# A change to a kernel

A Trainium2 kernel in raw Bass. Each change is traced through the code before it is run; then its result is given, and at the end why.

## The inputs

The reference program's inputs, by name, type and shape:

~~~text
dense_ctx: float32 [1024, 16]
ids: int32 [1024, 32]
tbl_0: float32 [12500, 16]
tbl_1: float32 [125000, 16]
tbl_2: float32 [12500, 16]
tbl_3: float32 [12500, 16]
tbl_4: float32 [1000, 16]
tbl_5: float32 [1250, 16]
tbl_6: float32 [1250, 16]
tbl_7: float32 [1250, 16]
tbl_8: float32 [125000, 16]
tbl_9: float32 [1250, 16]
tbl_10: float32 [1250, 16]
tbl_11: float32 [1250, 16]
tbl_12: float32 [1000, 16]
tbl_13: float32 [1000, 16]
tbl_14: float32 [12500, 16]
tbl_15: float32 [1000, 16]
tbl_16: float32 [1000, 16]
tbl_17: float32 [125000, 16]
tbl_18: float32 [1000, 16]
tbl_19: float32 [1000, 16]
tbl_20: float32 [12500, 16]
tbl_21: float32 [12500, 16]
tbl_22: float32 [1250, 16]
tbl_23: float32 [1250, 16]
tbl_24: float32 [1000, 16]
tbl_25: float32 [12500, 16]
tbl_26: float32 [125000, 16]
tbl_27: float32 [12500, 16]
tbl_28: float32 [12500, 16]
tbl_29: float32 [1000, 16]
tbl_30: float32 [1000, 16]
tbl_31: float32 [125000, 16]
W_top1: float32 [208, 512]
b_top1: float32 [512]
W_top2: float32 [512, 256]
b_top2: float32 [256]
W_top3: float32 [256, 1]
L0_rec_W0: float32 [32, 32, 64]
L0_rec_W1: float32 [32, 64, 64]
L0_rec_W2: float32 [32, 64, 64]
~~~

## The kernel

This version passes the check below. Lines that stand in the diff are not repeated here, as marked.

~~~python
from contextlib import ExitStack
import concourse.bass as bass
from concourse import mybir
F32 = mybir.dt.float32
I32 = mybir.dt.int32
ALU = mybir.AluOpType
ACT = mybir.ActivationFunctionType
AX_X = mybir.AxisListType.X
P = 128
BATCH = 1024
FIELDS = 32
DIM = 16
HK = 64
LAYERS = 3
TILES = BATCH // P
PAIRS = 2 * TILES
D_CHUNK = 4
CHUNK = D_CHUNK * P
WIDE = 2 * CHUNK
ROWS = FIELDS * DIM
STEPS = FIELDS // 2
Q = P // FIELDS
# ... lines 23 to 39 stand in the diff
        def sb(name, shape, dt=F32):
            return ctx.enter_context(nc.sbuf_tensor(name, shape, dt))
        def psum(name, shape):
            return ctx.enter_context(nc.psum_tensor(name, shape, F32))
        def sem(name):
            return ctx.enter_context(nc.semaphore(name))
        x0_rows = nc.dram_tensor("x0_rows", (2, FIELDS, WIDE), F32, kind="Internal").ap()
        x0_wide = sb("x0_wide", [P, 6, BLOCK * WIDE])
        dve_ring = sb("dve_ring", [P, DVE_RING, WIDE])
        pool_ring = sb("pool_ring", [P, POOL_RING, WIDE])
        l0_ring = sb("l0_ring", [P, L0_RING, CHUNK])
        gathered = sb("gathered", [P, ROWS])
        repeated = sb("repeated", [P, WRAP * DIM])
        rotated = sb("rotated", [P, P * DIM])
        x0_rot = sb("x0_rot", [P, WIDE])
# ... lines 55 to 67 stand in the diff
        free0 = x0_wide[:, 0:2, :].rearrange("p a n -> p (a n)")
        free1 = x0_wide[:, 2:4, :].rearrange("p a n -> p (a n)")
        taken = [0]
# ... lines 71 to 84 stand in the diff
        weights = sem("weights")
        weights_b = sem("weights_b")
        w0_added = sem("w0_added")
        idx_loaded = sem("idx_loaded")
        rows_gathered = sem("rows_gathered")
        rows_spread = sem("rows_spread")
        turned_made = sem("turned_made")
        x0_rot_made = sem("x0_rot_made")
        squares_made = sem("squares_made")
        x0_staged = sem("x0_staged")
        x0_loaded = [sem(f"x0_loaded{i}") for i in range(6)]
        l0_made = sem("l0_made")
        l0_used = sem("l0_used")
        dve_made = sem("dve_made")
        dve_used = sem("dve_used")
        pool_made = sem("pool_made")
        pool_used = sem("pool_used")
        layer_done = [sem(f"layer_done{l}") for l in range(LAYERS)]
# ... lines 103 to 109 stand in the diff
        mlp_done = sem("mlp_done")
        h1_made = sem("h1_made")
        h2_made = sem("h2_made")
        y_made = sem("y_made")
        y_written = sem("y_written")
        def out_count(layer, p):
            if layer == 0:
                return 1 if isinstance(p, int) and p == 0 else 3 * p
            if isinstance(p, int) and p == PAIRS - 1:
                return 3 * p + (2 if layer == 1 else 3)
            return 3 * p + (2 if layer == 1 else 4)
        def block_slot(h, block):
            return 2 * h + block if block < 2 else 2 + block
        def block_loads(it, h, block):
            return 32 * (it + 1) if block < 2 else 32 * (2 * it + h + 1)
        def x0_step(h, t):
            return x0_wide[:, block_slot(h, t // BLOCK), (t % BLOCK) * WIDE:(t % BLOCK + 1) * WIDE]
        def iterations(eng, body):
            body(0)
            with eng.Fori(1, TILES - 2) as it:
                body(it)
            body(TILES - 2)
            body(TILES - 1)
        def there(it, ahead):
            return not isinstance(it, int) or it + ahead < TILES
        block = ctx.enter_context(nc.Block())
        @block.sync
        def _(sp):
            def load_idx(tile):
                sp.dma_start(idx[:], ids[bass.ts(tile, P), :]).then_inc(idx_loaded, 16)
            def stage(p, h):
                sp.wait_ge(x0_rot_made, 2 * p + 2)
                sp.dma_start(x0_rows[h], x0_rot[0:FIELDS, :]).then_inc(x0_staged, 16)
            def load_block(h, blk):
                slot = block_slot(h, blk)
                rows = x0_rows[h].rearrange("(t a) n -> a t n", a=2)
                for a in range(2):
# ... lines 147 to 157 stand in the diff
            sp.dma_start(w_sb[0][:], w1.rearrange("m h k -> (m h) k").rearrange("(t p) k -> p t k", p=P)).then_inc(weights, 16)
            sp.dma_start(w_sb[1][:], w2.rearrange("m h k -> (m h) k").rearrange("(t p) k -> p t k", p=P)).then_inc(weights, 16)
            sp.dma_start(w0b_sb[:], w0_ba).then_inc(weights_b, 16)
            sp.wait_ge(rows_gathered, 16 * FIELDS)
            load_idx(1)
            stage(0, 0)
            sp.wait_ge(x0_staged, 16)
            for blk in range(BLOCKS):
                load_block(0, blk)
            stage(1, 1)
            sp.wait_ge(x0_staged, 32)
            load_block(1, 0)
            load_block(1, 1)
# ... lines 171 to 206 stand in the diff
                for f in fields:
# ... lines 208 to 245 stand in the diff
            def spread_rows(tile):
                act.wait_ge(rows_gathered, 16 * FIELDS * (tile + 1))
                if not isinstance(tile, int) or tile > 0:
                    act.wait_ge(turned_made, 20 * tile)
                whole = repeated[:, 0:Q * ROWS].rearrange("p (q n) -> p q n", q=Q)
                nc.scalar.copy(whole, gathered[:].unsqueeze(1).broadcast_to([P, Q, ROWS])).then_inc(rows_spread, 1)
                nc.scalar.copy(repeated[:, Q * ROWS:], gathered[:, 0:(WRAP - P) * DIM]).then_inc(rows_spread, 1)
                act.wait_ge(rows_spread, 3 * tile + 2)
                flat = repeated[:]
                windows = bass.AP(flat.tensor, flat.offset, [list(flat.ap[0]), [DIM, Q], [1, ROWS]])
                nc.scalar.copy(rotated[:].rearrange("p (q n) -> p q n", q=Q), windows).then_inc(rows_spread, 1)
            def take_x0(p):
                for c in range(2):
                    act.wait_ge(turned_made, 10 * p + c + 1)
                    if c == 0 and (not isinstance(p, int) or p > 0):
                        act.wait_ge(l0_made, L0_UNITS * p)
                        act.wait_ge(x0_staged, 16 * p)
                        act.wait_ge(layer_done[0], p)
                    nc.scalar.copy(x0_rot[:, c * CHUNK:(c + 1) * CHUNK], turned[:, c, :]).then_inc(x0_rot_made, 1)
                act.wait_ge(x0_rot_made, 2 * p + 2)
                nc.scalar.activation(squares[:], x0_rot[0:FIELDS, :], ACT.Square).then_inc(squares_made, 1)
            def finish(layer, p, h, tile):
# ... lines 268 to 281 stand in the diff
            take_x0(1)
            def body(it):
# ... lines 284 to 289 stand in the diff
                            spread_rows(it + 1)
                    elif there(it, 1):
# ... lines 292 to 301 stand in the diff
                    for j in range(width // P):
                        bank = x_ps[done % 4 // 2][:, done % 2 * CHUNK:(done % 2 + 1) * CHUNK]
                        done += 1
                        act.wait_ge(mlp_done, done)
                        nc.scalar.activation(dst[:, j, n * HALF:(n + 1) * HALF], bank, ACT.Relu,
                                             bias=bias[:, j:j + 1]).then_inc(made, 1)
# ... lines 308 to 338 stand in the diff
                    n = L0_UNITS * p + u
                    if not isinstance(n, int) or n >= L0_RING:
                        dve.wait_ge(l0_used, n - L0_RING + 1)
                    c = u % 2
                    nc.vector.tensor_tensor(l0_ring[:, u % L0_RING, :], x0_rot[:, c * CHUNK:(c + 1) * CHUNK],
                                            turned[:, c, :], ALU.mult).then_inc(l0_made, 1)
            dve.wait_ge(weights, 80)
            dve.wait_ge(weights_b, 16)
            nc.vector.tensor_tensor(w0_sb[:, 0:SHIFT_TILES - 1, :], w0_sb[:, 0:SHIFT_TILES - 1, :],
                                    w0b_sb[:, 0:SHIFT_TILES - 1, :], ALU.add).then_inc(w0_added, 1)
            for q in range(1, Q):
# ... lines 350 to 367 stand in the diff
            rotated_v = rotated[:].rearrange("p (f d) -> p d f", d=DIM)
            def turn(rows, first, h, c):
                for i in range(D_CHUNK):
                    d = 2 * D_CHUNK * h + D_CHUNK * c + i
                    last = nc.tensor.transpose(turned[:, c, i * P:(i + 1) * P], rows[:, d, first:first + P],
                                               ident_sb[:])
                last.then_inc(turned_made, 1)
            def turn_rotated(p, h, tile):
                if h == 0:
                    pe.wait_ge(rows_spread, 3 * (tile + 1))
                for c in range(2):
                    if not isinstance(p, int) or p > 0:
                        pe.wait_ge(l0_made, L0_UNITS * p - 1 + c)
                    turn(rotated_v, 0, h, c)
            def turn_shifted(p, h, u):
                c, t = u % 2, u // 2
                if t == 0:
                    pe.wait_ge(x0_rot_made, 2 * p + c + 1)
                else:
                    pe.wait_ge(l0_made, L0_UNITS * p + u - 1)
                turn(repeated_v, Q * (t + 1), h, c)
            def l0_contract(p, h, u):
# ... lines 390 to 426 stand in the diff
                                                tile[:, c * CHUNK:(c + 1) * CHUNK],
# ... lines 428 to 480 stand in the diff
                pe.wait_ge(h1_made, H1 // P * (n + 1) if n else 8 - 4)
                for j in range(H2 // P):
                    bank = x_ps[done % 4 // 2][:, done % 2 * CHUNK:(done % 2 + 1) * CHUNK]
                    if done - 3 <= 8:
                        pe.wait_ge(h1_made, done - 3)
                    for c in range(H1 // P):
                        last = nc.tensor.matmul(bank, wt2[:, c, j * P:(j + 1) * P], h1[:, c, cols],
# ... lines 488 to 500 stand in the diff
    from concourse.bass_utils import run_bass_kernel_spmd
    w0 = np.asarray(inputs["L0_rec_W0"])
    q, m, t = np.meshgrid(np.arange(Q), np.arange(FIELDS), np.arange(SHIFT_TILES), indexing="ij")
    a = ((m + q) % FIELDS).reshape(P, SHIFT_TILES)
    b = ((m + Q * (t + 1)) % FIELDS).reshape(P, SHIFT_TILES)
    arrays = {"w0_ab": w0[a, b], "w0_ba": w0[b, a], "w0_diag": w0[np.arange(FIELDS), np.arange(FIELDS)],
              "ident": np.eye(P, dtype=np.float32)}
    for name in ("b_top1", "b_top2", "W_top3"):
        arrays[name] = np.asarray(inputs[name]).reshape(-1, P).T
    for name in ["dense_ctx", "ids", "W_top1", "W_top2", "L0_rec_W1", "L0_rec_W2"] + \
            [f"tbl_{f}" for f in range(FIELDS)]:
        arrays[name] = np.asarray(inputs[name])
    nc = bacc.Bacc("TRN2", target_bir_lowering=False, num_devices=1)
    ap, feed = {}, {}
    for name, value in arrays.items():
        feed[f"in_{name}"] = np.ascontiguousarray(value)
        ap[name] = nc.dram_tensor(f"in_{name}", value.shape, mybir.dt.from_np(value.dtype), kind="ExternalInput").ap()
    out = nc.dram_tensor("out_y", (BATCH, 1), F32, kind="ExternalOutput").ap()
    cin_tower(nc, ap["dense_ctx"], ap["ids"], [ap[f"tbl_{f}"] for f in range(FIELDS)], ap["W_top1"], ap["b_top1"],
              ap["W_top2"], ap["b_top2"], ap["W_top3"], ap["w0_ab"], ap["w0_ba"], ap["w0_diag"],
              ap["L0_rec_W1"], ap["L0_rec_W2"], ap["ident"], out)
    result = run_bass_kernel_spmd(nc, [feed], core_ids=[0])
    return result.results[0]["out_y"]
~~~

## The check

Each version is built for the chip and then run in the instruction-level simulator with its race detector on. The run must end, and the outputs must be finite and agree with the reference within bounds. A version can fail by a data race, a semaphore race, a deadlock, NaN or inf, wrong values, a read of memory that it has not written, or a refusal by the build. The simulator fills memory that was never written with NaN and refuses most reads of bytes that still belong to an earlier tile.

## Change 1, to the kernel above

~~~diff
--- before.py
+++ after.py
@@ -23,17 +23,33 @@
 SHIFT_TILES = 4
 L0_UNITS = 2 * SHIFT_TILES
 WRAP = P + Q * SHIFT_TILES
-POOL_STEPS = (3, 7, 11, 15)
-DVE_STEPS = tuple(t for t in range(STEPS) if t not in POOL_STEPS)
-N_DVE, N_POOL = len(DVE_STEPS), len(POOL_STEPS)
-DVE_RING, POOL_RING, L0_RING = 4, 2, 4
-Z_STEP = 6
+POOL_STEPS = {(0, 1): (3, 7, 11, 15), (0, 2): (3, 7, 11), (1, 1): (3, 7, 11, 15), (1, 2): (3, 7, 11)}
+POOL_STEPS_FIRST = {(0, 1): (), (0, 2): (), (1, 1): (7, 15), (1, 2): (5, 11)}
+PHASES = tuple(POOL_STEPS)
+DVE_RING, POOL_RING, L0_RING = 5, 2, 4
+GATHERS = {(0, 2): range(0, 4), (1, 1): range(4, 14), (1, 2): range(14, 24), (0, 1): range(24, FIELDS)}
+L0_EARLY = {4: (0, 1), 8: (2, 3)}
+L0_LATE = (4, 5, 6, 7)
 BLOCK = 4
 BLOCKS = STEPS // BLOCK
 H1, H2 = 512, 256
 HALF = 512
-def before(steps, block):
-    return sum(t < BLOCK * (block + 1) for t in steps)
+REST = HK + DIM
+MLP_LOADS = 16 * 6
+def pool_steps(it, h, layer):
+    first = isinstance(it, int) and it == 0
+    return (POOL_STEPS_FIRST if first else POOL_STEPS)[h, layer]
+def dve_steps(it, h, layer):
+    return tuple(t for t in range(STEPS) if t not in pool_steps(it, h, layer))
+def in_tile(steps, it, h, layer):
+    return sum(len(steps(it, *phase)) for phase in PHASES[:PHASES.index((h, layer))])
+def made_before(steps, it, h, layer):
+    whole = [sum(len(steps(i, *phase)) for phase in PHASES) for i in (0, 1)]
+    if isinstance(it, int) and it == 0:
+        return in_tile(steps, it, h, layer)
+    return whole[1] * (it - 1) + (whole[0] + in_tile(steps, it, h, layer))
+for _ring, _steps in ((DVE_RING, dve_steps), (POOL_RING, pool_steps)):
+    assert all(sum(len(_steps(i, *phase)) for phase in PHASES) % _ring == 0 for i in (0, 1))
 def cin_tower(nc, dense_ctx, ids, tables, w_top1, b_top1, w_top2, b_top2, w_top3,
               w0_ab, w0_ba, w0_diag, w1, w2, ident, out):
     with ExitStack() as ctx:
@@ -55,13 +71,16 @@
         squares = sb("squares", [FIELDS, WIDE])
         x_sb = [sb(f"x_sb{l}", [P, WIDE]) for l in range(2)]
         layer_out = sb("layer_out", [P, LAYERS, 2, CHUNK])
-        z = sb("z", [P, LAYERS, BATCH])
+        z_half = sb("z_half", [P, LAYERS, P])
+        z_low = sb("z_low", [HK, LAYERS, P])
+        features = sb("features", [P, 2, BATCH])
         w0_sb = sb("w0_sb", [P, SHIFT_TILES, HK])
         w0b_sb = sb("w0b_sb", [P, SHIFT_TILES, HK])
         w0d_sb = sb("w0d_sb", [FIELDS, HK])
         w_sb = [sb(f"w_sb{l}", [P, STEPS, HK]) for l in (1, 2)]
         ident_sb = sb("ident_sb", [P, P])
         idx = sb("idx", [P, FIELDS], I32)
+        dense = sb("dense", [P, TILES, DIM])
         acc = [psum(f"acc{i}", [P, CHUNK]) for i in range(2)]
         x_ps = [psum(f"x_ps{l}", [P, WIDE]) for l in range(2)]
         turned = psum("turned", [P, 2, CHUNK])
@@ -71,14 +90,11 @@
         def mlp(n, rows=P):
             taken[0] += n
             return free0[0:rows, taken[0] - n:taken[0]]
-        wt1 = mlp(LAYERS * H1).rearrange("p (l j) -> p l j", l=LAYERS)
-        wt1d = mlp(H1, DIM)
+        wt1 = mlp(2 * H1).rearrange("p (c j) -> p c j", c=2)
         wt2 = mlp(H1 // P * H2).rearrange("p (c j) -> p c j", j=H2)
         wt3 = mlp(H2 // P)
         b1 = mlp(H1 // P)
         b2 = mlp(H2 // P)
-        dense = mlp(TILES * DIM).rearrange("p (t f) -> p t f", f=DIM)
-        dense_t = mlp(BATCH, DIM)
         y_sb = mlp(BATCH, 1)
         h1 = free1[:, 0:H1 // P * BATCH].rearrange("p (c n) -> p c n", n=BATCH)
         h2 = free1[:, H1 // P * BATCH:(H1 + H2) // P * BATCH].rearrange("p (c n) -> p c n", n=BATCH)
@@ -103,7 +119,10 @@
         x_ps_made = [sem(f"x_ps_made{l}") for l in range(2)]
         x_sb_made = [sem(f"x_sb_made{l}") for l in range(2)]
         layer_out_made = sem("layer_out_made")
+        z_half_made = [sem(f"z_half_made{l}") for l in range(LAYERS)]
+        z_low_made = [sem(f"z_low_made{l}") for l in range(LAYERS)]
         z_made = [sem(f"z_made{l}") for l in range(LAYERS)]
+        dense_loaded = sem("dense_loaded")
         mlp_loaded = sem("mlp_loaded")
         dense_turned = sem("dense_turned")
         dense_made = sem("dense_made")
@@ -147,11 +166,15 @@
                     dst = x0_wide[a * HK:(a + 1) * HK, slot, :].rearrange("p (t n) -> p t n", n=WIDE)
                     src = rows[a, blk * BLOCK:(blk + 1) * BLOCK, :].unsqueeze(0).broadcast_to([HK, BLOCK, WIDE])
                     sp.dma_start(dst, src).then_inc(x0_loaded[slot], 16)
-            def block_read(p, blk):
-                sp.wait_ge(dve_made, 2 * N_DVE * p + N_DVE + before(DVE_STEPS, blk))
+            def block_read(it, h, blk):
+                def through(steps):
+                    return made_before(steps, it, h, 2) + sum(t < BLOCK * (blk + 1) for t in steps(it, h, 2))
+                sp.wait_ge(dve_made, through(dve_steps))
                 sp.nop(nofuse=True)
-                sp.wait_ge(pool_made, 2 * N_POOL * p + N_POOL + before(POOL_STEPS, blk))
+                if not isinstance(it, int) or through(pool_steps) > 0:
+                    sp.wait_ge(pool_made, through(pool_steps))
             load_idx(0)
+            sp.dma_start(dense[:], dense_ctx.rearrange("(t p) f -> p t f", p=P)).then_inc(dense_loaded, 16)
             sp.dma_start(ident_sb[:], ident).then_inc(weights, 16)
             sp.dma_start(w0_sb[:], w0_ab).then_inc(weights, 16)
             sp.dma_start(w0d_sb[:], w0_diag).then_inc(weights, 16)
@@ -171,36 +194,32 @@
             def body(it):
                 for h in range(2):
                     p = 2 * it + h
-                    if there(it, 1):
-                        stage(p + 2, h)
                     if h == 0 and there(it, 2):
                         sp.wait_ge(rows_gathered, 16 * FIELDS * (it + 2))
                         load_idx(it + 2)
+                    if there(it, 1):
+                        stage(p + 2, h)
                     if h == 0 or there(it, 1):
                         for blk in (2, 3):
-                            block_read(p, blk)
+                            block_read(it, h, blk)
                             load_block(1 - h, blk)
                     if there(it, 1):
                         for blk in (0, 1):
                             if blk == 0:
                                 sp.wait_ge(x0_staged, 16 * (p + 3))
                                 sp.nop(nofuse=True)
-                            block_read(p, blk)
+                            block_read(it, h, blk)
                             load_block(h, blk)
             iterations(sp, body)
-            for l in range(LAYERS):
-                for a in range(2):
-                    sp.dma_start(wt1[a * HK:(a + 1) * HK, l, :], w_top1[l * HK:(l + 1) * HK, :]).then_inc(mlp_loaded, 16)
-            sp.dma_start(wt1d, w_top1[LAYERS * HK:, :]).then_inc(mlp_loaded, 16)
+            sp.dma_start(wt1[:, 0, :], w_top1[0:P, :]).then_inc(mlp_loaded, 16)
+            sp.dma_start(wt1[0:REST, 1, :], w_top1[P:, :]).then_inc(mlp_loaded, 16)
             sp.dma_start(wt2, w_top2.rearrange("(c p) j -> p c j", p=P)).then_inc(mlp_loaded, 16)
             sp.dma_start(wt3, w_top3).then_inc(mlp_loaded, 16)
             sp.dma_start(b1, b_top1).then_inc(mlp_loaded, 16)
             sp.dma_start(b2, b_top2).then_inc(mlp_loaded, 16)
-            sp.dma_start(dense, dense_ctx.rearrange("(t p) f -> p t f", p=P)).then_inc(mlp_loaded, 16)
             sp.wait_ge(y_made, BATCH // HALF)
             sp.dma_start(out.rearrange("n a -> a n"), y_sb).then_inc(y_written, 16)
             sp.wait_ge(y_written, 16)
-        MLP_LOADS = 16 * (2 * LAYERS + 6)
         @block.gpsimd
         def _(pool):
             def gather(fields):
@@ -208,38 +227,42 @@
                     pool.indirect_dma_start(
                         gathered[:, f * DIM:(f + 1) * DIM], None, tables[f],
                         bass.IndirectOffsetOnAxis(ap=idx[:, f:f + 1], axis=0)).then_inc(rows_gathered, 16)
-            def products(it, h, layer):
+            def phase(it, h, layer):
                 p = 2 * it + h
-                for i, t in enumerate(POOL_STEPS):
-                    n = 2 * N_POOL * p + (layer - 1) * N_POOL + i
+                steps = pool_steps(it, h, layer)
+                first = isinstance(it, int) and it == 0
+                fields = list(GATHERS[h, layer])
+                if not there(it, 1 if (h, layer) == (0, 1) else 2) or (first and (h, layer) == (0, 1)):
+                    fields = []
+                late = (h, layer) == (0, 2)
+                for i, t in enumerate(steps):
+                    n = made_before(pool_steps, it, h, layer) + i
                     if i == 0:
                         pool.wait_ge(x_sb_made[layer - 1], 4 * p + 4)
                     if layer == 1:
                         pool.wait_ge(x0_loaded[block_slot(h, t // BLOCK)], block_loads(it, h, t // BLOCK))
                     if not isinstance(n, int) or n >= POOL_RING:
                         pool.wait_ge(pool_used, n - POOL_RING + 1)
-                    slot = ((layer - 1) * N_POOL + i) % POOL_RING
+                    slot = (in_tile(pool_steps, it, h, layer) + i) % POOL_RING
                     nc.gpsimd.tensor_tensor(pool_ring[:, slot, :], x0_step(h, t), x_sb[layer - 1][:],
                                             ALU.mult).then_inc(pool_made, 1)
+                    if not late:
+                        share = -(-len(fields) // (len(steps) - i))
+                        gather(fields[:share])
+                        fields = fields[share:]
+                if fields and late:
+                    pool.wait_ge(idx_loaded, 16 * (it + 3))
+                    pool.wait_ge(rows_spread, 3 * (it + 1) + 2)
+                    pool.nop(nofuse=True)
+                gather(fields)
             pool.wait_ge(idx_loaded, 16)
             gather(range(FIELDS))
             pool.wait_ge(idx_loaded, 32)
             pool.wait_ge(rows_spread, 2)
             gather(range(FIELDS))
             def body(it):
-                products(it, 0, 1)
-                products(it, 0, 2)
-                if there(it, 2):
-                    pool.wait_ge(idx_loaded, 16 * (it + 3))
-                    pool.wait_ge(rows_spread, 3 * (it + 1) + 2)
-                    pool.nop(nofuse=True)
-                    gather(range(0, 8))
-                products(it, 1, 1)
-                if there(it, 2):
-                    gather(range(8, 20))
-                products(it, 1, 2)
-                if there(it, 2):
-                    gather(range(20, FIELDS))
+                for h, layer in PHASES:
+                    phase(it, h, layer)
             iterations(pool, body)
         @block.scalar
         def _(act):
@@ -268,14 +291,28 @@
                 a = acc[h]
                 act.wait_ge(layer_done[layer], p + 1)
                 if layer < 2:
-                    for x, made in ((x_ps[layer], x_ps_made[layer]), (x_sb[layer], x_sb_made[layer])):
-                        for c in range(2):
-                            for half in range(2):
-                                nc.scalar.activation(x[half * HK:(half + 1) * HK, c * CHUNK:(c + 1) * CHUNK],
-                                                     a[c * HK:(c + 1) * HK, :], ACT.Relu).then_inc(made, 1)
+                    for c in range(2):
+                        for half in range(2):
+                            nc.scalar.activation(x_ps[layer][half * HK:(half + 1) * HK, c * CHUNK:(c + 1) * CHUNK],
+                                                 a[c * HK:(c + 1) * HK, :], ACT.Relu).then_inc(x_ps_made[layer], 1)
+                if not isinstance(tile, int) or tile > 0:
+                    act.wait_ge(z_half_made[layer], tile)
+                nc.scalar.activation(layer_out[:, layer, h, :], a[:], ACT.Relu).then_inc(layer_out_made, 1)
+                if layer < 2:
+                    act.wait_ge(layer_out_made, out_count(layer, p))
+                    for c in range(2):
+                        for half in range(2):
+                            nc.scalar.copy(x_sb[layer][half * HK:(half + 1) * HK, c * CHUNK:(c + 1) * CHUNK],
+                                           layer_out[c * HK:(c + 1) * HK, layer, h, :]).then_inc(x_sb_made[layer], 1)
+            def lower(layer, tile):
+                act.wait_ge(z_half_made[layer], tile + 1)
                 if not isinstance(tile, int) or tile > 0:
                     act.wait_ge(z_made[layer], tile)
-                nc.scalar.activation(layer_out[:, layer, h, :], a[:], ACT.Relu).then_inc(layer_out_made, 1)
+                nc.scalar.copy(z_low[:, layer, :], z_half[HK:P, layer, :]).then_inc(z_low_made[layer], 1)
+            act.wait_ge(dense_turned, 1)
+            for c in range(2):
+                nc.scalar.copy(features[HK:REST, 1, c * CHUNK:(c + 1) * CHUNK],
+                               turned[0:DIM, c, :]).then_inc(dense_made, 1)
             spread_rows(0)
             take_x0(0)
             finish(0, 0, 0, 0)
@@ -284,6 +321,10 @@
                 for h in range(2):
                     p = 2 * it + h
                     finish(1, p, h, it)
+                    if h == 1:
+                        lower(0, it)
+                    elif not (isinstance(it, int) and it == 0):
+                        lower(2, it - 1)
                     if h == 0:
                         finish(0, p + 1, 1, it)
                         if there(it, 1):
@@ -292,10 +333,11 @@
                         finish(0, p + 1, 0, it + 1)
                     if there(it, 1):
                         take_x0(p + 2)
+                    if h == 1:
+                        lower(1, it)
                     finish(2, p, h, it)
             iterations(act, body)
-            act.wait_ge(dense_turned, 1)
-            nc.scalar.copy(dense_t, turned[0:DIM, :, :].rearrange("p a n -> p (a n)")).then_inc(dense_made, 1)
+            lower(2, TILES - 1)
             done = 0
             for width, bias, dst, made in ((H1, b1, h1, h1_made), (H2, b2, h2, h2_made)):
                 for n in range(BATCH // HALF):
@@ -308,31 +350,38 @@
             for n in range(BATCH // HALF):
                 done += 1
                 act.wait_ge(mlp_done, done)
-                nc.scalar.copy(y_sb[:, n * HALF:(n + 1) * HALF], acc[n][0:1, :]).then_inc(y_made, 1)
+                nc.scalar.copy(y_sb[:, n * HALF:(n + 1) * HALF], acc[n][32 * n:32 * n + 1, :]).then_inc(y_made, 1)
         @block.vector
         def _(dve):
-            def products(it, h, layer, summed=None):
+            def products(it, h, layer, between):
                 p = 2 * it + h
-                for i, t in enumerate(DVE_STEPS):
-                    n = 2 * N_DVE * p + (layer - 1) * N_DVE + i
+                for i, t in enumerate(dve_steps(it, h, layer)):
+                    n = made_before(dve_steps, it, h, layer) + i
                     if i == 0:
                         dve.wait_ge(x_ps_made[layer - 1], 4 * p + 4)
                     if layer == 1 and t % BLOCK == 0:
                         dve.wait_ge(x0_loaded[block_slot(h, t // BLOCK)], block_loads(it, h, t // BLOCK))
                     if not isinstance(n, int) or n >= DVE_RING:
                         dve.wait_ge(dve_used, n - DVE_RING + 1)
-                    slot = ((layer - 1) * N_DVE + i) % DVE_RING
+                    slot = (in_tile(dve_steps, it, h, layer) + i) % DVE_RING
                     nc.vector.tensor_tensor(dve_ring[:, slot, :], x0_step(h, t), x_ps[layer - 1][:],
                                             ALU.mult).then_inc(dve_made, 1)
-                    if i == Z_STEP and summed is not None:
-                        sum_over_d(*summed)
+                    if i + 1 in between:
+                        between[i + 1]()
             def sum_over_d(layer, tile):
                 dve.wait_ge(layer_out_made, out_count(layer, 2 * tile + 1))
-                nc.vector.tensor_reduce(z[:, layer, bass.ts(tile, P)],
+                if not isinstance(tile, int) or tile > 0:
+                    dve.wait_ge(z_low_made[layer], tile)
+                nc.vector.tensor_reduce(z_half[:, layer, :],
                                         layer_out[:, layer].rearrange("p h (d b) -> p b (h d)", b=P),
-                                        AX_X, ALU.add).then_inc(z_made[layer], 1)
-            def l0_products(p):
-                for u in range(L0_UNITS):
+                                        AX_X, ALU.add).then_inc(z_half_made[layer], 1)
+            def join_chunks(layer, tile):
+                rows = slice(HK, P) if layer == 1 else slice(0, HK)
+                dve.wait_ge(z_low_made[layer], tile + 1)
+                nc.vector.tensor_tensor(features[rows, layer // 2, bass.ts(tile, P)], z_half[0:HK, layer, :],
+                                        z_low[:, layer, :], ALU.add).then_inc(z_made[layer], 1)
+            def l0_products(p, units):
+                for u in units:
                     dve.wait_ge(turned_made, 10 * p + 3 + u)
                     if u == 0:
                         dve.wait_ge(x0_rot_made, 2 * p + 2)
@@ -350,18 +399,28 @@
                 rows = slice(q * FIELDS, (q + 1) * FIELDS)
                 nc.vector.tensor_tensor(w0_sb[rows, SHIFT_TILES - 1, :], w0_sb[rows, SHIFT_TILES - 1, :],
                                         w0b_sb[rows, SHIFT_TILES - 1, :], ALU.add).then_inc(w0_added, 1)
-            l0_products(0)
+            l0_products(0, range(L0_UNITS))
             def body(it):
                 first = isinstance(it, int) and it == 0
-                products(it, 0, 1, None if first else (2, it - 1))
-                l0_products(2 * it + 1)
-                products(it, 0, 2, (0, it))
-                products(it, 1, 1)
-                if there(it, 1):
-                    l0_products(2 * it + 2)
-                products(it, 1, 2, (1, it))
+                for h in range(2):
+                    p = 2 * it + h
+                    ahead = h == 0 or there(it, 1)
+                    products(it, h, 1, {i: lambda units=units: l0_products(p + 1, units)
+                                        for i, units in L0_EARLY.items()} if ahead else {})
+                    if h == 1:
+                        sum_over_d(0, it)
+                    elif not first:
+                        sum_over_d(2, it - 1)
+                    if ahead:
+                        l0_products(p + 1, L0_LATE)
+                    if h == 1:
+                        products(it, h, 2, {3: lambda: join_chunks(0, it), 6: lambda: sum_over_d(1, it),
+                                            10: lambda: join_chunks(1, it)})
+                    else:
+                        products(it, h, 2, {} if first else {3: lambda: join_chunks(2, it - 1)})
             iterations(dve, body)
             sum_over_d(2, TILES - 1)
+            join_chunks(2, TILES - 1)
         @block.tensor
         def _(pe):
             repeated_v = repeated[:].rearrange("p (f d) -> p d f", d=DIM)
@@ -390,37 +449,36 @@
                 c, t = u % 2, u // 2
                 pe.wait_ge(l0_made, L0_UNITS * p + u + 1)
                 last = nc.tensor.matmul(acc[h][c * HK:(c + 1) * HK, :], w0_sb[:, t, :], l0_ring[:, u % L0_RING, :],
-                                        start=False, stop=(t == SHIFT_TILES - 1))
+                                        start=(t == 0), stop=False)
                 last.then_inc(l0_used, 1)
-                return last
-            def layer0(p, h, first_pair=False):
+            def layer0(p, h):
+                if not isinstance(p, int) or p > 1:
+                    pe.wait_ge(layer_out_made, 3 * p - 2)
+                for u in (0, 1, 2, 3):
+                    l0_contract(p, h, u)
+                for u in (6, 7):
+                    turn_shifted(p, h, u)
+                for u in (4, 5, 6, 7):
+                    l0_contract(p, h, u)
                 pe.wait_ge(squares_made, p + 1)
-                if not first_pair:
-                    pe.wait_ge(layer_out_made, 3 * p - 2)
                 for c in range(2):
-                    nc.tensor.matmul(acc[h][c * HK:(c + 1) * HK, :], w0d_sb[:], squares[:, c * CHUNK:(c + 1) * CHUNK],
-                                     start=True, stop=False)
-                for t in range(SHIFT_TILES):
-                    if t + 1 < SHIFT_TILES:
-                        turn_shifted(p, h, 2 * t + 2)
-                        turn_shifted(p, h, 2 * t + 3)
-                    l0_contract(p, h, 2 * t)
-                    last = l0_contract(p, h, 2 * t + 1)
-                return last
+                    last = nc.tensor.matmul(acc[h][c * HK:(c + 1) * HK, :], w0d_sb[:],
+                                            squares[:, c * CHUNK:(c + 1) * CHUNK], start=False, stop=True)
+                last.then_inc(layer_done[0], 1)
             def contract(it, h, layer, between):
                 p = 2 * it + h
                 pe.wait_ge(layer_out_made, out_count(layer - 1, p))
                 i_dve = i_pool = 0
                 for t in range(STEPS):
-                    if t in POOL_STEPS:
-                        at = (layer - 1) * N_POOL + i_pool
-                        pe.wait_ge(pool_made, 2 * N_POOL * p + at + 1)
-                        tile, used = pool_ring[:, at % POOL_RING, :], pool_used
+                    if t in pool_steps(it, h, layer):
+                        pe.wait_ge(pool_made, made_before(pool_steps, it, h, layer) + i_pool + 1)
+                        tile = pool_ring[:, (in_tile(pool_steps, it, h, layer) + i_pool) % POOL_RING, :]
+                        used = pool_used
                         i_pool += 1
                     else:
-                        at = (layer - 1) * N_DVE + i_dve
-                        pe.wait_ge(dve_made, 2 * N_DVE * p + at + 1)
-                        tile, used = dve_ring[:, at % DVE_RING, :], dve_used
+                        pe.wait_ge(dve_made, made_before(dve_steps, it, h, layer) + i_dve + 1)
+                        tile = dve_ring[:, (in_tile(dve_steps, it, h, layer) + i_dve) % DVE_RING, :]
+                        used = dve_used
                         i_dve += 1
                     for c in range(2):
                         last = nc.tensor.matmul(acc[h][c * HK:(c + 1) * HK, :], w_sb[layer - 1][:, t, :],
@@ -428,53 +486,65 @@
                                                 start=(t == 0), stop=(t == STEPS - 1))
                     last.then_inc(used, 1)
                     if t == STEPS - 1:
-                        pe.wait_ge(used, 2 * (N_POOL if t in POOL_STEPS else N_DVE) * p + at + 1)
+                        n = (i_pool if used is pool_used else i_dve)
+                        steps = pool_steps if used is pool_used else dve_steps
+                        pe.wait_ge(used, made_before(steps, it, h, layer) + n)
                         pe.sem_inc(layer_done[layer], 1)
                     if t in between:
                         between[t]()
-            def finish_layer0(p):
-                pe.wait_ge(l0_used, L0_UNITS * (p + 1))
-                pe.sem_inc(layer_done[0], 1)
+            pe.wait_ge(dense_loaded, 16)
             pe.wait_ge(weights, 80)
+            for t in range(TILES):
+                last = nc.tensor.matmul(turned[0:DIM, t // D_CHUNK, t % D_CHUNK * P:(t % D_CHUNK + 1) * P],
+                                        dense[:, t, :], ident_sb[:], start=True, stop=True)
+            last.then_inc(dense_turned, 1)
+            pe.wait_ge(dense_made, 2)
             turn_rotated(0, 0, 0)
-            turn_shifted(0, 0, 0)
-            turn_shifted(0, 0, 1)
+            for u in range(2):
+                turn_shifted(0, 0, u)
             pe.wait_ge(w0_added, Q)
-            layer0(0, 0, first_pair=True)
-            finish_layer0(0)
+            for u in (2, 3, 4, 5):
+                turn_shifted(0, 0, u)
+                if u == 3:
+                    l0_contract(0, 0, 0)
+                    l0_contract(0, 0, 1)
+            for u in (6, 7):
+                turn_shifted(0, 0, u)
+            for u in range(2, L0_UNITS):
+                l0_contract(0, 0, u)
+            pe.wait_ge(squares_made, 1)
+            for c in range(2):
+                last = nc.tensor.matmul(acc[0][c * HK:(c + 1) * HK, :], w0d_sb[:], squares[:, c * CHUNK:(c + 1) * CHUNK],
+                                        start=False, stop=True)
+            last.then_inc(layer_done[0], 1)
             turn_rotated(1, 1, 0)
             def body(it):
                 for h in range(2):
                     p = 2 * it + h
                     ahead = h == 0 or there(it, 1)
-                    early = {12: lambda: turn_shifted(p + 1, 1 - h, 0), 13: lambda: turn_shifted(p + 1, 1 - h, 1)}
-                    contract(it, h, 1, early if ahead else {})
+                    def shifted(u):
+                        turn_shifted(p + 1, 1 - h, u)
+                        turn_shifted(p + 1, 1 - h, u + 1)
+                    contract(it, h, 1, {4: lambda: shifted(0), 9: lambda: shifted(2), 13: lambda: shifted(4)}
+                             if ahead else {})
                     if ahead:
                         layer0(p + 1, 1 - h)
-                        finish_layer0(p + 1)
                     contract(it, h, 2, {8: lambda: turn_rotated(p + 2, h, it + 1)} if there(it, 1) else {})
             iterations(pe, body)
             pe.wait_ge(mlp_loaded, MLP_LOADS)
-            for t in range(TILES):
-                last = nc.tensor.matmul(turned[0:DIM, t // D_CHUNK, t % D_CHUNK * P:(t % D_CHUNK + 1) * P],
-                                        dense[:, t, :], ident_sb[:], start=True, stop=True)
-            last.then_inc(dense_turned, 1)
-            for l in range(LAYERS):
-                pe.wait_ge(z_made[l], TILES)
             done = 0
             for n in range(BATCH // HALF):
                 cols = slice(n * HALF, (n + 1) * HALF)
+                for l in range(LAYERS):
+                    pe.wait_ge(z_made[l], HALF // P * (n + 1))
                 for j in range(H1 // P):
                     out_cols = slice(j * P, (j + 1) * P)
                     bank = x_ps[done % 4 // 2][:, done % 2 * CHUNK:(done % 2 + 1) * CHUNK]
                     if done >= 4:
                         pe.wait_ge(h1_made, done - 3)
-                    for l in range(LAYERS):
-                        nc.tensor.matmul(bank, wt1[:, l, out_cols], z[:, l, cols], start=(l == 0), stop=False)
-                    if done == 0:
-                        pe.wait_ge(dense_made, 1)
-                    nc.tensor.matmul(bank, wt1d[:, out_cols], dense_t[:, cols], start=False, stop=True)\
-                        .then_inc(mlp_done, 1)
+                    nc.tensor.matmul(bank, wt1[:, 0, out_cols], features[:, 0, cols], start=True, stop=False)
+                    nc.tensor.matmul(bank, wt1[0:REST, 1, out_cols], features[0:REST, 1, cols],
+                                     start=False, stop=True).then_inc(mlp_done, 1)
                     done += 1
             for n in range(BATCH // HALF):
                 cols = slice(n * HALF, (n + 1) * HALF)
@@ -488,13 +558,14 @@
                                                 start=(c == 0), stop=(c == H1 // P - 1))
                     last.then_inc(mlp_done, 1)
                     done += 1
-            for n in range(BATCH // HALF):
-                cols = slice(n * HALF, (n + 1) * HALF)
-                pe.wait_ge(h2_made, H2 // P * (n + 1))
-                for c in range(H2 // P):
-                    last = nc.tensor.matmul(acc[n][0:1, :], wt3[:, c:c + 1], h2[:, c, cols],
+            pe.wait_ge(h2_made, H2 // P * BATCH // HALF)
+            for c in range(H2 // P):
+                for n in range(BATCH // HALF):
+                    last = nc.tensor.matmul(acc[n][32 * n:32 * n + 1, :], wt3[:, c:c + 1],
+                                            h2[:, c, n * HALF:(n + 1) * HALF],
                                             start=(c == 0), stop=(c == H2 // P - 1))
-                last.then_inc(mlp_done, 1)
+                    if c == H2 // P - 1:
+                        last.then_inc(mlp_done, 1)
 def kernel(**inputs):
     import numpy as np
     import concourse.bacc as bacc
~~~

### Trace

1. Hunks in order.
 - Constants: per-phase `POOL_STEPS`, `POOL_STEPS_FIRST` for tile 0, `DVE_RING` 4→5, `GATHERS`, `L0_EARLY`/`L0_LATE`, `made_before`.
 - Buffers: `z` becomes `z_half`, `z_low` and `features`; `dense` gets its own tile; the MLP views shrink.
 - Semaphores: `z_half_made`, `z_low_made`, `dense_loaded`.
 - SP: `block_read` counts, `load_idx` moved before `stage`, `wt1` in two loads, `MLP_LOADS` 96.
 - Pool: `phase` mixes gathers with products.
 - ACT: `finish` fills `x_sb` from `layer_out`; `lower` is new; the dense copy moves to the start.
 - DVE: `between` callbacks, `join_chunks`, layer-0 products split early and late.
 - PE: squares last in `acc`, dense matmul first, shifted turns at t=4, 9, 13, final rows in two column tiles.

2. Space. The new ring slot adds 4096 B; `z` frees 12288 B and its replacements take 1536+1536+8192+512=11776 B. The total is 98304+20480+8192+8192+2048+9216+8192+4096+4096+8192+12288+1536+1536+8192+1024+1024+256+8192+512+128+512=206208 B. The Trainium skill's SBUF page gives about 208 KiB usable, 212992 B. It fits. The MLP views take 1024+1024+2+4+2+1024=3080 of 8192 words.

3. Ring indices. Steady tiles have 14 Pool and 50 DVE steps; tile 0 has 4 and 60. Since 14 and 4 divide by 2 and 50 and 60 by 5, `in_tile % RING` matches the running count, and the assertion holds.

4. Gathers. Tile 0 gathers fields 0–3 of tile 2 in (0,2), 4–13 in (1,1) and 14–23 in (1,2); tile 1 adds 24–31 in (0,1). That reaches 16*32*3, which SP's `rows_gathered` wait for it=1 asks for. SP's `load_idx(it+2)` then waits for Pool phase (it,0,1), whose x0 blocks SP loaded in the previous body. This order closes.

5. Dense path. `dense` is loaded under `dense_loaded`, PE waits 16, ACT copies `turned[0:16]` to `features[64:80, 1]`, and PE waits `dense_made` 2 before reusing `turned`. Rows 128–207 of `w_top1` match partitions 0–79 of chunk 1: layer 2 in 0–63, dense in 64–79. Every byte read is written.

6. Sums. `sum_over_d` waits `z_low_made` before overwriting `z_half`; `lower` waits `z_half_made` and `z_made`; `join_chunks` waits `z_low_made` tile+1, which comes after the sum through ACT. For layer 2, tile it-1: sum after `products(it,0,1)`, `lower` after `finish(1,p)`, join inside `products(it,0,2)`. No cycle in that chain.

7. Start-up on PE. `turn_rotated(0)` gives `turned_made` 2, eight shifted turns give 10, `turn_rotated(1, 1, 0)` gives 12. DVE `l0_products(0)`: u=4 needs `l0_used` 1, which PE supplies after u=3; shifted 6 and 7 need `l0_made` 5 and 6, both reachable; u=6 needs `l0_used` 3, supplied after shifted 7. Pair 0 completes.

8. Interleaving of early layer-0 products, steady tile first. Do DVE and PE meet at the same step? DVE in (0,1) takes t=0,1,2,4,5,6,8,9,10,12,13,14. `if i + 1 in between` with key 4 fires after the fourth product, t=4. PE calls `shifted(0)` after contracting t=4. All operands up to t=4 exist, so PE gets there. Key 8 falls after t=9, and PE's `shifted(2)` is after t=9. They match.

9. Same question for tile 0. `POOL_STEPS_FIRST[(0, 1)]` is `()`, so `dve_steps(0,0,1)` is 0..15. After i=3 DVE has produced t=0,1,2,3 and `dve_made` is 4. The callback runs `l0_products(1, (0, 1))`, whose first line is `dve.wait_ge(turned_made, 10 * p + 3 + u)`, that is 13 with p=1, u=0.

10. Who brings `turned_made` from 12 to 13? Only `turn`, called next through `shifted(0)` in `contract(0, 0, 1, ...)`, at key 4: `if t in between` runs after the matmuls of t=4. Before those matmuls PE executes `pe.wait_ge(dve_made, made_before(dve_steps, it, h, layer) + i_dve + 1)`: made_before 0, i_dve 4, so 5. Does any other engine raise `dve_made`? Only the DVE product `.then_inc(dve_made, 1)`, and the fifth product stands behind the DVE wait of step 9. Does anything else raise `turned_made`? The dense matmuls raise `dense_turned`, so no.

11. So DVE waits for 13 with `dve_made` at 4, and PE waits for 5 with `turned_made` at 12. The ring is not the obstacle: five slots hold the four products. ACT cannot break it either; it waits for `layer_done[1]`, which PE raises only after this contraction. The cycle has no timing in it. Phase (1,1) of tile 0, with Pool steps 7 and 15, has the same misfit: the fourth DVE product is t=3.

12. Remaining places, briefly. `l0_contract` with `start=(t == 0)` clears only its own two quadrants, since the halves c are 64 partitions apart, as the Trainium skill's PSUM page puts the zero region; the squares then accumulate. The last matmuls write `acc[1]` at partition 32 and ACT reads that partition. `mlp_done` counts 8+4+2. `lower(2, 7)`, the last sum and the last join are ordered. No other fault appears.

13. Weighing. No printed access before step 11 is unordered or unwritten, and no operand looks refusable. The stall occurs in tile 0 at the fifth step of the first contraction, on every schedule. The forecast is that the run stops there with DVE and PE waiting on each other.

Verdict before the run: it deadlocks (chance of passing: 3 in 100).

### Result

The version deadlocked.

~~~text
DeadlockException: Deadlock detected!
simulate(): machine quiescent with 52 timeline(s) still parked — deadlock:
  core 0 I-1381: parked on SemWait { wait: SyncWait { sync_type: semaphore, id: 106, ant_name: Some("turned_made"), wait_mode: sem_ge_imm, wait_value: Some(13), wait_reg: None }, receive_overhead_ns: 11 }
  core 0 I-2416: parked on SemWait { wait: SyncWait { sync_type: semaphore, id: 118, ant_name: Some("dve_made"), wait_mode: sem_ge_imm, wait_value: Some(5), wait_reg: None }, receive_overhead_ns: 29 }
  core 0 I-513: parked on SemWait { wait: SyncWait { sync_type: semaphore, id: 105, ant_name: Some("rows_spread"), wait_mode: sem_ge_imm, wait_value: Some(5), wait_reg: None }, receive_overhead_ns: 8 }
  core 0 I-83: parked on SemWait { wait: SyncWait { sync_type: semaphore, id: 107, ant_name: S
~~~

## Trying a fix

Steps 9 to 11 found it: I-1381 waits for `turned_made` 13, I-2416 for `dve_made` 5. The message is cut inside I-83. The repair must key `L0_EARLY` by step for every phase, covering key 8 and phase (1,1) of tile 0 too.

~~~diff
--- before.py
+++ after.py
@@ -29,5 +29,5 @@
 DVE_RING, POOL_RING, L0_RING = 5, 2, 4
 GATHERS = {(0, 2): range(0, 4), (1, 1): range(4, 14), (1, 2): range(14, 24), (0, 1): range(24, FIELDS)}
-L0_EARLY = {4: (0, 1), 8: (2, 3)}
+L0_EARLY = {4: (0, 1), 9: (2, 3)}
 L0_LATE = (4, 5, 6, 7)
 BLOCK = 4
@@ -406,6 +406,7 @@
                     p = 2 * it + h
                     ahead = h == 0 or there(it, 1)
-                    products(it, h, 1, {i: lambda units=units: l0_products(p + 1, units)
-                                        for i, units in L0_EARLY.items()} if ahead else {})
+                    products(it, h, 1, {sum(s <= t for s in dve_steps(it, h, 1)):
+                                        lambda units=units: l0_products(p + 1, units)
+                                        for t, units in L0_EARLY.items()} if ahead else {})
                     if h == 1:
                         sum_over_d(0, it)
~~~

The callbacks now fire after 5 and 10 products in tile 0 phase (0,1), 5 and 9 in (1,1), and still 4 and 8 in steady tiles. Each count includes t=4 or t=9, so PE reaches `shifted(0)` and `shifted(2)`. Five ring slots hold t=0 to 4. No buffer or semaphore total changes. The risk left is a fault in later phases, the new sums or the final layers, which this stall hid. Chance of passing: 85 in 100.

The patched version passed the check.

The run confirms that the first stall is gone and no second fault shows; the patched version was not run on a chip. The patch cures it and gives up no part of the change: in tile 0 the early layer-0 products start after one or two more DVE products. "The repair must key `L0_EARLY` by step" is too strong: earlier PE keys in `contract` would also do. The mends for key 8 and phase (1,1) were not tested alone.

## Why change 1 failed

The deciding rule comes from the code: a DVE wait placed between products must be satisfiable by the other engines without a later DVE product. Before the change `l0_products` stood after all products of its phase, and one fixed `DVE_STEPS` served every tile.

A chip would hang as well: the Trainium skill's debugging page names unsatisfiable semaphore waits as a cause of hangs.

The trace in hindsight. The forecast of the trace was right, and steps 9 to 11 decided it. Step 8 was correct for steady tiles; step 9 asked the same of tile 0, where the step lists differ. The misfit in (1,1) of tile 0, named in step 11, follows by the same arithmetic but never showed in a run of its own; the patched version removes it together with the first. The byte sum of 206208 and the start-up count of 12 recount correctly. The first result settles that the build accepted the kernel and that the start-up of step 7 completes; the pass of the patched version bears out the order that steps 4 to 6 and 12 found in the rest.

To carry over. When work is split differently in a first iteration and two engines interleave at fixed positions, recount for each split which step the n-th product is, and check that the partner's matching position needs no product beyond it.
